# A change to a kernel

A Trainium2 kernel in raw Bass. Each change is traced through the code before it is run; then its result is given, and at the end why.

## The inputs

From the reference program:

~~~python
kernel_name = 'mk_seq_postln_d1_jaxref_r8_513749'
_drawn_inputs = setup_inputs
def setup_inputs(seed: int=0):
    np.random.seed(seed)
    _w = jnp.asarray
    def _L0_attn_setup():
        import jax, jax.numpy as jnp
        import numpy as np
        import math
        FEATURE_DIM = 128
        NUM_HEADS = 16
        HEAD_SIZE = FEATURE_DIM // NUM_HEADS
        key = jax.random.key(seed)
        ks = jax.random.split(key, 5)
        B, T, C = (4, 256, FEATURE_DIM)
        scale = 1.0 / math.sqrt(C)
        x = jax.random.normal(ks[0], (B, T, C), dtype=jnp.float32)
        W_qkv = jax.random.uniform(ks[1], (3 * C, C), jnp.float32, -scale, scale)
        b_qkv = jax.random.uniform(ks[2], (3 * C,), jnp.float32, -scale, scale)
        W_out = jax.random.uniform(ks[3], (C, C), jnp.float32, -scale, scale)
        b_out = jax.random.uniform(ks[4], (C,), jnp.float32, -scale, scale)
        return {'x': x, 'W_qkv': W_qkv, 'b_qkv': b_qkv, 'W_out': W_out, 'b_out': b_out}
    _L0_attn_in = _L0_attn_setup()
    def _L0_ffn_setup():
        import jax, jax.numpy as jnp
        import numpy as np
        NUM_EXPERTS = 8
        TOP_K = 2
        ROUTE_SCALE = 1.0
        DIM = 128
        HID = 128
        B, S = (2, 512)
        key = jax.random.key(seed)
        ks = jax.random.split(key, 9)
        sc = 0.05
        return {'x': jax.random.normal(ks[0], (B, S, DIM), dtype=jnp.float32), 'gate_w': jax.random.normal(ks[1], (NUM_EXPERTS, DIM), dtype=jnp.float32) * sc, 'w1': jax.random.normal(ks[2], (NUM_EXPERTS, HID, DIM), dtype=jnp.float32) * sc, 'w2': jax.random.normal(ks[3], (NUM_EXPERTS, DIM, HID), dtype=jnp.float32) * sc, 'w3': jax.random.normal(ks[4], (NUM_EXPERTS, HID, DIM), dtype=jnp.float32) * sc, 'sw1': jax.random.normal(ks[5], (HID, DIM), dtype=jnp.float32) * sc, 'sw2': jax.random.normal(ks[6], (DIM, HID), dtype=jnp.float32) * sc, 'sw3': jax.random.normal(ks[7], (HID, DIM), dtype=jnp.float32) * sc, 'expert_bias': jnp.zeros((NUM_EXPERTS,), dtype=jnp.float32)}
    _L0_ffn_in = _L0_ffn_setup()
    _d = {'L0_attn_x': _L0_attn_in['x'], 'L0_attn_W_qkv': _L0_attn_in['W_qkv'], 'L0_attn_b_qkv': _L0_attn_in['b_qkv'], 'L0_attn_W_out': _L0_attn_in['W_out'], 'L0_attn_b_out': _L0_attn_in['b_out'], 'L0_ffn_gate_w': _L0_ffn_in['gate_w'], 'L0_ffn_w1': _L0_ffn_in['w1'], 'L0_ffn_w2': _L0_ffn_in['w2'], 'L0_ffn_w3': _L0_ffn_in['w3'], 'L0_ffn_sw1': _L0_ffn_in['sw1'], 'L0_ffn_sw2': _L0_ffn_in['sw2'], 'L0_ffn_sw3': _L0_ffn_in['sw3'], 'L0_ffn_expert_bias': _L0_ffn_in['expert_bias']}
    _x0 = _d['L0_attn_x']
    _d['L0_attn_x'] = jax.random.normal(jax.random.fold_in(jax.random.key(seed), 1), (32, 256, 128), dtype=_x0.dtype)
    del _x0
    return _d
def setup_inputs(seed=0):
    import zlib
    import numpy as np
    out = dict(_drawn_inputs(seed))
    spreads = {'L0_ffn_expert_bias': (0.0, 0.31)}
    factors = {'L0_ffn_gate_w': 2.791}
    for name, (base, spread) in spreads.items():
        noise = np.random.default_rng([zlib.crc32(name.encode()), seed]).standard_normal(out[name].shape)
        drawn = base * np.exp(spread * noise) if base else spread * noise
        out[name] = jnp.asarray(drawn.astype(out[name].dtype))
    for name, factor in factors.items():
        out[name] = (out[name] * factor).astype(out[name].dtype)
    return out
~~~

## The kernel

This version passes the check below. Parts that the changes do not touch are left out, as marked.

~~~python
from contextlib import ExitStack
import numpy as np
import concourse.bass as bass
from concourse import mybir
ALU = mybir.AluOpType
ACT = mybir.ActivationFunctionType
AX_X = mybir.AxisListType.X
F32 = mybir.dt.float32
BF16 = mybir.dt.bfloat16
F32R = mybir.dt.float32r
P = 128
RING = 4
PARTS = 3
QPART = (0, 0, 0, 1, 1, 2)
KPART = (0, 1, 2, 0, 1, 0)
TWO_ONES = float(np.array([0x3F803F80], np.uint32).view(np.float32)[0])
HALF = 64
class Batch:
    def __init__(self, i, c, batches):
        self.i, self.c = i, c
        self.n = i * RING + c
        self.ring = c % RING
        self.looped = not isinstance(i, int)
        self.live = self.looped or 0 <= c < batches
    def later(self, k):
        assert not self.looped or self.c >= k
        return self.c >= k
    def count(self, per, more):
        assert per * self.c + more >= 0
        return self.i * (RING * per) + (per * self.c + more)
    def lap(self, per, more):
        return self.i * per + (per * (self.c // RING) + more)
def attention_moe_layer(nc, x, xT, wqT, wkT, wvT, bq, bk, bv, woT, bo, gateT, ebias, rank, w1T, w3T, w2T, out):
    C, N = xT.shape
    B = 32
    T = N // B
    NT = T // P
    D = 8
    H = C // D
    E = gateT.shape[1]
    NE = E + 1
    TILES = N // P
    SCALE = float(D) ** -0.5
    EPS = 1e-5
    G = 512
    GT = G // P
    GROUPS = N // G
    NC = len(QPART)
    ROWS = NC * D
    PAIRS = H // 2
    assert C == P and H == 16 and NT == 2 and ROWS + 2 <= HALF
    with ExitStack() as ctx:
        def sb(name, shape, dt=F32):
            return ctx.enter_context(nc.sbuf_tensor(name, shape, dt))
        def sem(name):
            return ctx.enter_context(nc.semaphore(name))
        q_parts_dram = nc.dram_tensor("q_parts_dram", [RING, H, D, NC, T], BF16, kind="Internal").ap()
        k_parts_dram = nc.dram_tensor("k_parts_dram", [RING, H, D, NC, T], BF16, kind="Internal").ap()
        x1_dram = nc.dram_tensor("x1_dram", [TILES, P, C], F32, kind="Internal").ap()
        route_dram = nc.dram_tensor("route_dram", [TILES, E, P], F32, kind="Internal").ap()
        wq_sb, wk_sb, wv_sb, wo_sb = (sb(n, [P, C]) for n in ("wq_sb", "wk_sb", "wv_sb", "wo_sb"))
        bq_sb, bk_sb, bqs = sb("bq_sb", [P, 1]), sb("bk_sb", [P, 1]), sb("bqs", [P, 1])
        bv_sb = sb("bv_sb", [P, 1])
        bo_sb = sb("bo_sb", [P, C])
        gate_sb = sb("gate_sb", [P, E])
        ebias_sb, rank_sb = sb("ebias_sb", [P, E]), sb("rank_sb", [P, E])
        w_hi, w_lo = ([sb(f"{part}_{n}", [P, NE, P], F32R) for n in ("w1", "w3", "w2")] for part in ("hi", "lo"))
        ident, ident_bf = sb("ident", [P, P]), sb("ident_bf", [P, P], BF16)
        minus_half, ones = sb("minus_half", [P, GT]), sb("ones", [P, NT, 2, PAIRS])
        x1T = sb("x1T", [P, N])
        logits = sb("logits", [P, TILES, E])
        xT_sb = [sb(f"xT_sb{r}", [P, T]) for r in range(RING)]
        x_sb = [sb(f"x_sb{r}", [P, NT, C]) for r in range(2)]
        q_stack = [sb(f"q_stack{r}", [P, PAIRS, T], BF16) for r in range(RING)]
        k_stack = [sb(f"k_stack{r}", [P, PAIRS, T], BF16) for r in range(RING)]
        v_aug = [sb(f"v_aug{r}", [P, 2 * NT, 2, 4, 32]) for r in range(RING)]
        negmax = [sb(f"negmax{r}", [P, NT, H]) for r in range(2)]
        qf, kf, rq, rk = (sb(n, [P, T]) for n in ("qf", "kf", "rq", "rk"))
# ... lines 79 to 85 stand in the diff
        attc = sb("attc", [P, T])
        x_bo = sb("x_bo", [P, NT, C])
        res = sb("res", [P, NT, C])
        stats, mv = sb("stats", [P, NT, 6]), sb("mv", [P, NT, 2])
# ... lines 90 to 104 stand in the diff
        max_in = [sem(f"max_in{r}") for r in range(RING)]
        v_set = sem("v_set")
        max_mm, max_red = sem("max_mm"), sem("max_red")
        max_hi_set, max_lo_set, max_T, max_rows_set = sem("max_hi_set"), sem("max_lo_set"), sem("max_T"), sem("max_rows_set")
        score_mm, exp_done = sem("score_mm"), sem("exp_done")
        av_mm, att_sb = sem("av_mm"), sem("att_sb")
        tok_T, recip_set, att_norm = sem("tok_T"), sem("recip_set"), sem("att_norm")
        back_T, attc_set = sem("back_T"), sem("attc_set")
        y_mm, xbo_set, res_set = sem("y_mm"), sem("xbo_set"), sem("res_set")
# ... lines 114 to 128 stand in the diff
        DVE_SCORES, DVE_FIRST, DVE_SECOND, DVE_WEIGHTS = (-2, 4), (-2, 10), (-1, 4), (-1, 10)
        ACT_ROUTE = 4
        assert EARLY // NT <= B - 7
        FIRST, LOOPS = 3, (B - 8) // RING
        def slots(engine, body):
            for s in range(-4, FIRST):
                body(Slot(0, s))
# ... lines 136 to 153 stand in the diff
        w2_whole = v_aug[0][:].rearrange("p j u g c -> p (j u g c)").rearrange("p (n c) -> p n c", c=P)
        x_hi, x_lo = ([sb(f"x_{part}{r}", [P, G], F32R) for r in range(2)] for part in ("hi", "lo"))
        hs_hi, hs_lo = ([sb(f"hs_{part}{r}", [P, G], F32R) for r in range(DEPTH)] for part in ("hi", "lo"))
        w_stage = [x1T[:, m * NE * P:(m + 1) * NE * P].rearrange("p (n c) -> p n c", n=NE) for m in range(3)]
        best = sb("best", [P, TILES])
        stats2, mv2 = sb("stats2", [P, GT, 6]), sb("mv2", [P, GT, 2])
        var_eps2, rstd2 = sb("var_eps2", [P, GT]), sb("rstd2", [P, GT])
        up1_ps, up3_ps, down_ps = banks[0:3], banks[3:6], banks[6:8]
        exp_logits, route_step, weights_T, weightsT_set = (sem(n) for n in ("exp_logits", "route_step", "weights_T", "weightsT_set"))
        route_out = [sem(f"route_out{n}") for n in range(2)]
        weight_in, x1_in = [sem(f"weight_in{e}") for e in range(E)], [sem(f"x1_in{r}") for r in range(2)]
        w2_in, w_hi_set, w_lo_set, x_hi_set, x_lo_set = (sem(n) for n in ("w2_in", "w_hi_set", "w_lo_set", "x_hi_set", "x_lo_set"))
        gated_set, up_mm, act_set, hid_set, square_set, hids_set, down_mm = (
            sem(n) for n in ("gated_set", "up_mm", "act_set", "hid_set", "square_set", "hids_set", "down_mm"))
        hs_hi_set, hs_lo_dve, hs_lo_pool = sem("hs_hi_set"), sem("hs_lo_dve"), sem("hs_lo_pool")
        outT_set, out_T, res2_set, stats2_set, mv2_set, eps2_set, rstd2_set, y_set, y_out = (
            sem(n) for n in ("outT_set", "out_T", "res2_set", "stats2_set", "mv2_set", "eps2_set", "rstd2_set",
# ... lines 171 to 210 left out
        def _(sp):
            sp.dma_start(wq_sb[:], wqT).then_inc(w_in, 16)
            def load(b):
# ... lines 214 to 225 left out
            def slot(t):
# ... lines 227 to 266 left out
                if b.live:
                    sp.wait_ge(split_step, b.count(6, 6))
                    for part in range(PARTS):
                        first, count = QPART.index(part), QPART.count(part)
# ... lines 271 to 301 left out
        def _(pool):
# ... lines 303 to 309 left out
            pool.tensor_copy(ident_bf[:], ident[:]).then_inc(consts_set, 1)
            def split_x(g, r):
                pool.wait_ge(x_hi_set, g + 1)
                pool.tensor_tensor(x_lo[r][:], x1T[:, bass.ds(g * G, G)], x_hi[r][:], ALU.subtract).then_inc(x_lo_set, 1)
            def slot(t):
# ... lines 315 to 317 left out
                if b.live:
                    negated = negmax[b.ring % 2][:].rearrange("p i (u g) -> p i u g", u=2)
                    two = max_two[b.ring % 2]
                    pool.wait_ge(max_red, b.count(H, H))
# ... lines 322 to 326 left out
                b = t.norm
                if b.live:
# ... lines 329 to 331 left out
                    if b.later(1):
                        pool.wait_ge(x1_T, b.count(1, 0))
                        pool.wait_ge(x1_kept, b.count(16, 0))
                b = t.tail
                if b.live:
                    if b.c == 0 and not b.looped:
                        pool.wait_ge(c_in, 16 * 8)
                    pool.wait_ge(x_in[b.ring], b.lap(16, 16))
                    if b.later(1):
                        pool.wait_ge(res_set, b.count(1, 0))
                    pool.tensor_tensor(x_bo[:], x_sb[b.ring % 2][:], bo_sb[:].unsqueeze(1).to_broadcast([P, NT, C]), ALU.add).then_inc(xbo_set, 1)
                b = t.norm
                if b.live:
# ... lines 345 to 352 stand in the diff
                    for full, rest, parts in ((qf, rq, q_parts[b.ring % 2]), (kf, rk, k_parts[b.ring % 2])):
                        pool.tensor_tensor(rest[:], full[:], parts[:, 0, :], ALU.subtract).then_inc(split_step, 1)
                        pool.tensor_tensor(parts[:, 1, :], full[:], parts[:, 0, :], ALU.subtract).then_inc(split_step, 1)
                    pool.wait_ge(split_step, b.count(6, 2))
                    pool.tensor_tensor(q_parts[b.ring % 2][:, 2, :], rq[:], q_parts[b.ring % 2][:, 1, :], ALU.subtract).then_inc(split_step, 1)
                    pool.wait_ge(split_step, b.count(6, 4))
                    pool.tensor_tensor(k_parts[b.ring % 2][:, 2, :], rk[:], k_parts[b.ring % 2][:, 1, :], ALU.subtract).then_inc(split_step, 1)
                    if b.c == RING and not b.looped:
# ... lines 361 to 366 stand in the diff
                n, g = (n, g) if n >= 0 else (n + NE, g - 1)
                pool.tensor_tensor(hs_lo[n % DEPTH][:], (hid_s if n else hid)[n % DEPTH], hs_hi[n % DEPTH][:], ALU.subtract).then_inc(hs_lo_pool, 1)
            def group(g, r):
                for n in range(NE):
                    if n:
# ... lines 372 to 374 left out
                        pool.wait_ge(square_set, g * E + n)
                        pool.tensor_tensor(hid_s[n % DEPTH], hid[n % DEPTH], weight2_b[n - 1],
# ... lines 377 to 392 left out
        def _(act_e):
            def split_x(g, r):
                if not isinstance(g, int) or g:
                    act_e.wait_ge(up_mm, (g - 1) * (2 * NE))
                nc.scalar.activation(x_hi[r][:], x1T[:, bass.ds(g * G, G)], ACT.Copy).then_inc(x_hi_set, 1)
            def load_constants():
                for dst, src in ((wo_sb, woT), (bo_sb, bo.to_broadcast([P, C])),
                                 (gate_sb, gateT), (ebias_sb, ebias.to_broadcast([P, E])), (rank_sb, rank.to_broadcast([P, E])),
                                 (w_stage[0], w1T), (w_stage[1], w3T), (w_stage[2], w2T)):
                    act_e.dma_start(dst[:], src).then_inc(c_in, 16)
                for head in range(H):
                    half, u, hh = head // 8, head // 4 % 2, head % 4
                    row = half * 64 + hh * 2 * D + u * D
                    act_e.dma_start(bv_sb[row:row + D, :], bv[0, 0:1, head * D:head * D + D].rearrange("o d -> d o")).then_inc(bv_in, 16)
            def slot(t):
                if not t.soft.looped and t.soft.c == B:
                    act_e.wait_ge(x1T_kept, G // T)
                    split_x(0, 0)
                if not t.soft.looped and t.soft.c == B + 1:
                    act_e.wait_ge(av_mm, 4 * B)
                    act_e.dma_start(w2_whole, w2T[:, 0:w2_whole.shape[1]]).then_inc(w2_in, 16)
                for h in range(H):
# ... lines 415 to 423 stand in the diff
                    b = t.tail
                    if b.live and h == ACT_ATT:
                        act_e.wait_ge(av_mm, b.count(4, 4))
                        if b.later(1):
                            act_e.wait_ge(tok_T, b.count(1, 0))
                        nc.scalar.activation(attT[:], av_ps[:].rearrange("p (a t) -> p a t", a=2), ACT.Copy).then_inc(att_sb, 1)
                    if b.live and h == ACT_ATTC:
                        act_e.wait_ge(back_T, b.count(1, 1))
                        if b.c == 0 and not b.looped:
# ... lines 433 to 446 stand in the diff
                        if b.later(RING):
                            act_e.wait_ge(av_mm, b.count(4, 4 * (1 - RING)))
                        elif not b.later(1):
                            act_e.wait_ge(v_clear, 2 * RING)
# ... lines 451 to 473 stand in the diff
                        act_e.wait_ge(c_in, 16 * 8)
                        for m in range(3):
                            nc.scalar.activation(w_hi[m][:], w_stage[m], ACT.Copy).then_inc(w_hi_set, 1)
            slots(act_e, slot)
            act_e.wait_ge(logits_set, B)
            nc.scalar.activation(scores[:, EARLY:TILES, :], logits[:, EARLY:TILES, :], ACT.Exp, scale=-1.0).then_inc(exp_logits, 1)
            def drain(g, r):
# ... lines 481 to 483 left out
                nc.scalar.activation(outT[:], down_ps[r][:], ACT.Copy).then_inc(outT_set, 1)
            def square(g, e):
                act_e.wait_ge(weight_in[e], g * 16 + 16)
                if past(g, 1):
                    act_e.wait_ge(hids_set, g * E + (e - E + 1))
                nc.scalar.activation(weight2_b[e], weight_b[e], ACT.Square).then_inc(square_set, 1)
            def high_part(g, n):
# ... lines 491 to 496 left out
                nc.scalar.activation(hs_hi[n % DEPTH][:], (hid_s if n % NE else hid)[n % DEPTH], ACT.Copy).then_inc(hs_hi_set, 1)
            act_e.wait_ge(x1T_kept, B)
            def group(g, r):
                for n in range(NE):
                    if n:
                        act_e.wait_ge(gated_set, g * E + n)
# ... lines 503 to 506 left out
                    nc.scalar.activation(act[n % DEPTH], gated[n % DEPTH] if n else up1_ps[0][:], ACT.Silu).then_inc(act_set, 1)
                    if n < E:
# ... lines 509 to 517 left out
            for n in range(HI_LAG):
                if (n - HI_LAG) % NE in SPLIT:
                    high_part(GROUPS, n - HI_LAG)
# ... lines 521 to 553 stand in the diff
                    pe.wait_ge(exp_done, b.count(H, 4 * quad + 4))
                if quad == 0 and j == 0:
                    pe.wait_ge(v_set, b.count(2, 2))
                    if b.later(1):
# ... lines 558 to 564 stand in the diff
                pe.matmul(ps[:], w_hi[m][:, n, :], hi[:], start=start, stop=False)
                pe.matmul(ps[:], w_lo[m][:, n, :], hi[:], start=False, stop=False)
                return pe.matmul(ps[:], w_hi[m][:, n, :], lo[:], start=False, stop=stop)
# ... lines 568 to 574 left out
            def routing_by_tile(ps, first, last, n):
                pe.wait_ge(route_step, n * ROUTE_STEPS)
                for c in range(first, last):
                    mm = pe.transpose(ps[:, c * P:(c + 1) * P], weights[:, CHUNK * c:CHUNK * (c + 1), :].rearrange("p a e -> p (a e)"), ident[:])
                mm.then_inc(weights_T, 1)
            def slot(t):
                if not t.soft.looped and t.soft.c == B:
                    pe.wait_ge(max_red, H * B)
                    routing_by_tile(max_ps[2], 0, CHUNKS - 1, 1)
                if not t.soft.looped and t.soft.c == B + 1:
                    pe.wait_ge(w_lo_set, 3)
                    pe.wait_ge(exp_done, H * B)
                    pe.wait_ge(att_sb, B)
# ... lines 588 to 687 stand in the diff
                    pe.wait_ge(res2_set, g - 1)
                if n % NE in WHOLE:
                    if n % NE:
# ... lines 691 to 699 left out
            def by_tokens(g, r):
                pe.wait_ge(outT_set, g)
                for i in range(GT):
                    mm = pe.transpose(down_ps[r][:, i * P:(i + 1) * P], outT[:, i * P:(i + 1) * P], ident[:])
                mm.then_inc(out_T, 1)
# ... lines 705 to 721 left out
        def _(dve):
# ... lines 723 to 760 left out
            def routing_to_sbuf(ps, first, last, n):
                dve.wait_ge(weights_T, n)
                nc.vector.tensor_copy(weightsT[:, first:last, :], ps[:, first * P:last * P].rearrange("p (c t) -> p c t", t=P)).then_inc(weightsT_set, 1)
            def slot(t):
                if not t.soft.looped and t.soft.c == B:
                    routing_to_sbuf(max_ps[2], 0, CHUNKS - 1, 1)
                for h in range(H):
                    if not t.soft.looped and (t.soft.c - B, h) == DVE_SCORES:
                        dve.wait_ge(c_in, 16 * 8)
                        dve.wait_ge(exp_logits, 1)
                        dve.wait_ge(score_mm, H * (B - 2))
                        biased_scores(0, EARLY)
                    if not t.soft.looped and (t.soft.c - B, h) == DVE_FIRST:
                        first_choice(0, EARLY)
                    if not t.soft.looped and (t.soft.c - B, h) == DVE_SECOND:
                        second_choice(0, EARLY)
                    if not t.soft.looped and (t.soft.c - B, h) == DVE_WEIGHTS:
                        weights_of_both(0, EARLY)
                    if t.norm.live and h == DVE_AGGR:
                        dve.wait_ge(stats_set, t.norm.count(NT, NT))
                    b = t.maxi
                    if b.live:
                        dve.wait_ge(max_mm, b.count(H, h + 1))
# ... lines 784 to 792 stand in the diff
                        dve.wait_ge(mv_set, b.count(NT, NT))
# ... lines 794 to 803 stand in the diff
                        if b.later(1):
                            prev = Batch(b.i, b.c - 1, B)
                            dve.wait_ge(max_in[prev.ring], prev.lap(32, 32))
                        nc.vector.tensor_copy(max_rows[:], max_rows_ps).then_inc(max_rows_set, 1)
# ... lines 808 to 829 stand in the diff
                e = n - 1
                dve.wait_ge(up_mm, g * (2 * NE) + (2 * n + 1))
                if past(g, 1) or n > DEPTH:
                    dve.wait_ge(act_set, done(g, n - DEPTH))
                dve.wait_ge(weight_in[e], g * 16 + 16)
                nc.vector.tensor_tensor(gated[n % DEPTH], up1_ps[n % DEPTH][:], weight_b[e], ALU.mult).then_inc(gated_set, 1)
            def hidden(g, n):
# ... lines 837 to 840 left out
                elif n > DEPTH or past(g, 1):
# ... lines 842 to 848 left out
            def stats_of(g, r):
# ... lines 850 to 856 left out
                nc.vector.tensor_tensor(res2[:], down_ps[r][:].rearrange("p (i c) -> p i c", i=GT), x1_sb[r][:], ALU.add).then_inc(res2_set, 1)
                dve.wait_ge(res2_set, g)
                for i in range(GT):
                    nc.vector.bn_stats(stats2[:, i, :], res2[:, i, :]).then_inc(stats2_set, 1)
            def aggregate(g):
# ... lines 862 to 866 left out
                nc.vector.tensor_scalar(var_eps2[:], mv2[:, :, 1], EPS, None, ALU.add).then_inc(eps2_set, 1)
            def norm(g):
# ... lines 869 to 912 left out
def kernel(**inputs):
# ... lines 914 to 917 left out
    C = x.shape[-1]
    D, P_ = 8, 128
    H = C // D
    E = a["L0_ffn_gate_w"].shape[0]
# ... lines 922 to 953 left out
~~~

## The check

Each version is built for the chip and then run in the instruction-level simulator with its race detector on. The run must end, and the outputs must be finite and agree with the reference within bounds. A version can fail by a data race, a semaphore race, a deadlock, NaN or inf, wrong values, a read of memory that it has not written, or a refusal by the build. The simulator fills memory that was never written with NaN and refuses most reads of bytes that still belong to an earlier tile.

## Change 1, to the kernel above

~~~diff
--- before.py
+++ after.py
@@ -79,7 +79,7 @@
         q_parts, k_parts = ([sb(f"{n}{r}", [P, PARTS, T], BF16) for r in range(2)] for n in ("q_parts", "k_parts"))
         max_two = [sb(f"max_two{r}", [P, NT, 2, 2, PAIRS], BF16) for r in range(2)]
         max_rows = sb("max_rows", [2 * H, T], BF16)
-        probs = [sb(f"probs{r}", [P, NT, T]) for r in range(8)]
+        probs = [sb(f"probs{r}", [P, NT, T]) for r in range(H)]
         attT = sb("attT", [P, 2, T])
         recip_sum = sb("recip_sum", [P, 8 * NT, 2])
         att_tok = sb("att_tok", [P, 8 * NT, 2, D])
@@ -90,15 +90,15 @@
         var_eps, rstd = sb("var_eps", [P, NT]), sb("rstd", [P, NT])
         x1_new, x1T_new = sb("x1_new", [P, NT, C]), sb("x1T_new", [P, T])
         banks = [ctx.enter_context(nc.psum_tensor(f"bank{n}", [P, 512], F32)) for n in range(8)]
-        max_ps, score_ps, av_ps = banks[0:3], banks[3:5], banks[5]
-        misc_act, misc_dve = banks[6], banks[7]
-        max_rows_ps = misc_dve[0:2 * H, T:2 * T].bitcast(BF16)[:, 0:T]
+        max_ps, score_ps, av_ps, misc = banks[0:3], banks[3:6], banks[6], banks[7]
+        max_rows_ps = misc[0:2 * H, 0:T].bitcast(BF16)[:, 0:T]
+        gate_ps = misc[:, T:T + NT * E].rearrange("p (i e) -> p i e", i=NT)
         wv_in, bv_in = sem("wv_in"), sem("bv_in")
         w_in, xT_in, x_in = sem("w_in"), [sem(f"xT_in{r}") for r in range(RING)], [sem(f"x_in{r}") for r in range(RING)]
         c_in = sem("c_in")
         k_ones, v_clear, consts_set = sem("k_ones"), sem("v_clear"), sem("consts_set")
         bqs_set = sem("bqs_set")
-        qk_mm, v_mm = sem("qk_mm"), sem("v_mm")
+        q_mm, k_mm, v_mm = sem("q_mm"), sem("k_mm"), sem("v_mm")
         qk_f = sem("qk_f")
         split_step, parts_out = sem("split_step"), sem("parts_out")
         stack_in = [sem(f"stack_in{r}") for r in range(RING)]
@@ -114,15 +114,15 @@
         stats_set, mv_set, eps_set, rstd_set = sem("stats_set"), sem("mv_set"), sem("eps_set"), sem("rstd_set")
         x1_set, x1_kept, x1_T, x1T_set, x1T_kept = (sem(n) for n in ("x1_set", "x1_kept", "x1_T", "x1T_set", "x1T_kept"))
         gate_mm, logits_set = sem("gate_mm"), sem("logits_set")
-        MAX_BANK = [h % 3 for h in range(H - 1)] + [1]
-        MAX_BACK = [next(d for d in range(1, H) if MAX_BANK[(h - d) % H] == MAX_BANK[h]) for h in range(H)]
+        BANK = [h % 3 for h in range(H - 1)] + [1]
+        BACK = [next(d for d in range(1, H) if BANK[(h - d) % H] == BANK[h]) for h in range(H)]
         class Slot:
             def __init__(self, i, s):
-                self.load, self.proj, self.stack, self.maxi, self.neg, self.soft, self.tail, self.norm = (
-                    Batch(i, s + k, B) for k in (5, 4, 3, 2, 1, 0, -1, -2))
-        PE_MAX, PE_V, PE_X1T, PE_TOK, PE_QK, PE_GATE, PE_BACK, PE_Y = 1, 5, 6, 8, 7, 11, 12, 15
-        DVE_AGGR, DVE_MAX, DVE_TOK, DVE_GATE, DVE_RES = 1, 2, 9, 12, 15
-        ACT_ATT, ACT_X1T, ACT_V, ACT_Q, ACT_K, ACT_ATTC = 2, 6, 6, 8, 9, 13
+                self.load, self.proj, self.stack, self.maxi, self.neg, self.soft, self.tail, self.norm, self.gated = (
+                    Batch(i, s + k, B) for k in (5, 4, 3, 2, 1, 0, -1, -2, -3))
+        PE_Y, PE_MAX, PE_V, PE_Q, PE_K, PE_TOK, PE_X1T, PE_BACK = range(PAIRS)
+        DVE_RES, DVE_AGGR, DVE_MAX, DVE_TOK = 1, 2, 3, 11
+        ACT_ATT, ACT_V, ACT_Q, ACT_K, ACT_X1T, ACT_ATTC = 4, 5, 7, 9, 13, 15
         CHUNK = P // E
         CHUNKS = TILES // CHUNK
         EARLY = (CHUNKS - 1) * CHUNK
@@ -136,18 +136,18 @@
             with engine.Fori(0, LOOPS) as i:
                 for s in range(FIRST, FIRST + RING):
                     body(Slot(i, s))
-            for s in range(FIRST + RING * LOOPS, B + 2):
+            for s in range(FIRST + RING * LOOPS, B + 3):
                 body(Slot(0, s))
         DEPTH = 3
         LAG, HID_LAG, LO_LAG, HI_LAG, POOL_LAG = 4, 1, 3, 1, 1
         places = [stack[:].rearrange("p h t -> p (h t)").bitcast(F32)[:, n * G:(n + 1) * G]
-                  for stack in q_stack + k_stack for n in range(PAIRS * T // 2 // G)]
-        places += [sb(f"place{n}", [P, G])[:] for n in range(16)]
+                  for stack in q_stack[:2] + k_stack[:2] + q_stack[2:] + k_stack[2:] for n in range(PAIRS * T // 2 // G)]
+        places += [sb(f"place{n}", [P, G])[:] for n in range(8)]
         def take(count):
             return [places.pop(0) for _ in range(count)]
         scores, biased, equal, weights, first_sel = (v.rearrange("p (a e) -> p a e", e=E) for v in take(5))
         gated, act, hid, hid_s = (take(DEPTH) for _ in range(4))
-        weight_b, weight2_b = [v[:].rearrange("p j t -> p (j t)") for v in probs], take(E)
+        weight_b, weight2_b = ([v[:].rearrange("p j t -> p (j t)") for v in probs[n:n + E]] for n in (0, E))
         weightsT, outT, y_sb, res2 = take(4)
         weightsT, y_sb, res2 = (v.rearrange("p (a c) -> p a c", c=P) for v in (weightsT, y_sb, res2))
         x1_sb = [v.rearrange("p (a c) -> p a c", c=P) for v in take(2)]
@@ -345,8 +345,6 @@
                     for i in range(NT):
                         pool.tensor_scalar(x1_new[:, i, :], res[:, i, :], mv[:, i, 0:1], rstd[:, i:i + 1],
                                            ALU.subtract, ALU.mult).then_inc(x1_set, 1)
-                    pool.wait_ge(x1T_set, b.count(1, 1))
-                    pool.tensor_copy(x1T[:, bass.ds(b.n * T, T)], x1T_new[:]).then_inc(x1T_kept, 1)
                 b = t.proj
                 if b.live:
                     pool.wait_ge(qk_f, b.count(4, 4))
@@ -361,6 +359,10 @@
                         for m in range(3):
                             pool.wait_ge(w_hi_set, m + 1)
                             pool.tensor_tensor(w_lo[m][:], w_stage[m], w_hi[m][:], ALU.subtract).then_inc(w_lo_set, 1)
+                b = t.norm
+                if b.live:
+                    pool.wait_ge(x1T_set, b.count(1, 1))
+                    pool.tensor_copy(x1T[:, bass.ds(b.n * T, T)], x1T_new[:]).then_inc(x1T_kept, 1)
             slots(pool, slot)
             def low_part(g, n):
                 pool.wait_ge(hs_hi_set, split_done(g, n))
@@ -415,9 +417,9 @@
                     b = t.soft
                     if b.live:
                         act_e.wait_ge(score_mm, b.count(H, h + 1))
-                        if h % 4 == 0 and b.later(1) or h >= 8 and h % 4 == 0:
-                            act_e.wait_ge(av_mm, b.count(4, h // 4 - 1))
-                        nc.scalar.activation(probs[h % 8][:], score_ps[h % 2][:].rearrange("p (j t) -> p j t", j=NT), ACT.Exp).then_inc(exp_done, 1)
+                        if h % 4 == 0 and b.later(1):
+                            act_e.wait_ge(av_mm, b.count(4, h // 4 - 3))
+                        nc.scalar.activation(probs[h][:], score_ps[BANK[h]][:].rearrange("p (j t) -> p j t", j=NT), ACT.Exp).then_inc(exp_done, 1)
                     if not b.looped and b.c == B - 3 and h == ACT_ROUTE:
                         act_e.wait_ge(logits_set, EARLY // NT)
                         nc.scalar.activation(scores[:, 0:EARLY, :], logits[:, 0:EARLY, :], ACT.Exp, scale=-1.0).then_inc(exp_logits, 1)
@@ -433,14 +435,14 @@
                             act_e.wait_ge(bv_in, 16 * H)
                         if b.later(1):
                             act_e.wait_ge(y_mm, b.count(1, 0))
-                        nc.scalar.activation(attc[:], misc_act[:, 0:T], ACT.Identity, bias=bv_sb[:, 0:1]).then_inc(attc_set, 1)
+                        nc.scalar.activation(attc[:], misc[:, 0:T], ACT.Identity, bias=bv_sb[:, 0:1]).then_inc(attc_set, 1)
                     b = t.norm
                     if b.live and h == ACT_X1T:
                         act_e.wait_ge(x1_T, b.count(1, 1))
                         if b.later(1):
                             act_e.wait_ge(gate_mm, b.count(1, 0))
                             act_e.wait_ge(x1T_kept, b.count(1, 0))
-                        nc.scalar.activation(x1T_new[:], misc_act[:, 0:T], ACT.Copy).then_inc(x1T_set, 1)
+                        nc.scalar.activation(x1T_new[:], misc[:, 0:T], ACT.Copy).then_inc(x1T_set, 1)
                     b = t.stack
                     if b.live and h == ACT_V:
                         act_e.wait_ge(v_mm, b.count(1, 1))
@@ -451,23 +453,24 @@
                         for u in range(2):
                             nc.scalar.activation(
                                 v_aug[b.ring][:, :, u, :, D * u:D * u + D],
-                                misc_dve[:, 0:T].rearrange("p (a u g d) -> p a u g d", u=2, g=4, d=D)[:, :, u], ACT.Copy).then_inc(v_set, 1)
+                                misc[:, 0:T].rearrange("p (a u g d) -> p a u g d", u=2, g=4, d=D)[:, :, u], ACT.Copy).then_inc(v_set, 1)
                     b = t.proj
                     if b.live and h == ACT_Q:
                         if b.c == 0 and not b.looped:
                             act_e.wait_ge(w_in, 16 * 4)
                             nc.scalar.activation(bqs[:], bq_sb[:], ACT.Copy, scale=SCALE).then_inc(bqs_set, 1)
                             act_e.wait_ge(bqs_set, 1)
-                        act_e.wait_ge(qk_mm, b.count(1, 1))
+                        act_e.wait_ge(q_mm, b.count(1, 1))
                         if b.later(1):
                             act_e.wait_ge(split_step, b.count(6, 0))
                         if b.later(2):
                             act_e.wait_ge(parts_out, b.count(96, -96))
-                        nc.scalar.activation(qf[:], misc_act[:, 0:T], ACT.Identity, bias=bqs[:, 0:1], scale=SCALE).then_inc(qk_f, 1)
-                        nc.scalar.activation(q_parts[b.ring % 2][:, 0, :], misc_act[:, 0:T], ACT.Identity, bias=bqs[:, 0:1], scale=SCALE).then_inc(qk_f, 1)
+                        nc.scalar.activation(qf[:], misc[:, 0:T], ACT.Identity, bias=bqs[:, 0:1], scale=SCALE).then_inc(qk_f, 1)
+                        nc.scalar.activation(q_parts[b.ring % 2][:, 0, :], misc[:, 0:T], ACT.Identity, bias=bqs[:, 0:1], scale=SCALE).then_inc(qk_f, 1)
                     if b.live and h == ACT_K:
-                        nc.scalar.activation(kf[:], misc_act[:, T:2 * T], ACT.Identity, bias=bk_sb[:, 0:1]).then_inc(qk_f, 1)
-                        nc.scalar.activation(k_parts[b.ring % 2][:, 0, :], misc_act[:, T:2 * T], ACT.Identity, bias=bk_sb[:, 0:1]).then_inc(qk_f, 1)
+                        act_e.wait_ge(k_mm, b.count(1, 1))
+                        nc.scalar.activation(kf[:], misc[:, 0:T], ACT.Identity, bias=bk_sb[:, 0:1]).then_inc(qk_f, 1)
+                        nc.scalar.activation(k_parts[b.ring % 2][:, 0, :], misc[:, 0:T], ACT.Identity, bias=bk_sb[:, 0:1]).then_inc(qk_f, 1)
                         if b.c == 0 and not b.looped:
                             load_constants()
                     if b.live and h == 12 and b.c == RING and not b.looped:
@@ -521,33 +524,29 @@
             drain(GROUPS, 1)
         @block.tensor
         def _(pe):
-            def both_scores(shifted, ahead, h):
+            def shifted_scores(b, h, j):
+                if j == 0 and h == 0:
+                    pe.wait_ge(max_in[b.ring], b.lap(32, 32))
+                    if b.c == 0 and not b.looped:
+                        pe.wait_ge(c_in, 16 * 8)
+                if j == 0 and (b.later(1) or h >= BACK[h]):
+                    pe.wait_ge(exp_done, b.count(H, h + 1 - BACK[h]))
+                first, last = HALF * (h % 2), HALF * (h % 2) + ROWS + 2
+                mm = pe.matmul(score_ps[BANK[h]][:, j * T:(j + 1) * T], k_stack[b.ring][first:last, h // 2, j * P:(j + 1) * P],
+                               q_stack[b.ring][first:last, h // 2, :], start=True, stop=True)
+                if j == NT - 1:
+                    mm.then_inc(score_mm, 1)
+            def row_maxima_scores(b, h, i):
+                if i == 0 and h == 0:
+                    pe.wait_ge(stack_in[b.ring], b.lap(64, 64))
+                if i == 0 and (b.later(1) or h >= BACK[h]):
+                    pe.wait_ge(max_red, b.count(H, h + 1 - BACK[h]))
                 other = 1 - h % 2
-                if shifted.live:
-                    if h == 0:
-                        pe.wait_ge(max_in[shifted.ring], shifted.lap(32, 32))
-                        if shifted.c == 0 and not shifted.looped:
-                            pe.wait_ge(c_in, 16 * 8)
-                    if shifted.later(1) or h >= 2:
-                        pe.wait_ge(exp_done, shifted.count(H, h - 1))
-                if ahead.live:
-                    if h == 0:
-                        pe.wait_ge(stack_in[ahead.ring], ahead.lap(64, 64))
-                    if ahead.later(1) or h >= MAX_BACK[h]:
-                        pe.wait_ge(max_red, ahead.count(H, h + 1 - MAX_BACK[h]))
-                for n in range(NT):
-                    if shifted.live:
-                        first, last = HALF * (h % 2), HALF * (h % 2) + ROWS + 2
-                        mm = pe.matmul(score_ps[h % 2][:, n * T:(n + 1) * T], k_stack[shifted.ring][first:last, h // 2, n * P:(n + 1) * P],
-                                       q_stack[shifted.ring][first:last, h // 2, :], start=True, stop=True)
-                        if n == NT - 1:
-                            mm.then_inc(score_mm, 1)
-                    if ahead.live:
-                        first, last = HALF * other, HALF * other + ROWS
-                        mm = pe.matmul(max_ps[MAX_BANK[h]][:, n * T:(n + 1) * T], q_stack[ahead.ring][first:last, h // 2, n * P:(n + 1) * P],
-                                       k_stack[ahead.ring][first:last, h // 2, :], start=True, stop=True)
-                        if n == NT - 1:
-                            mm.then_inc(max_mm, 1)
+                first, last = HALF * other, HALF * other + ROWS
+                mm = pe.matmul(max_ps[BANK[h]][:, i * T:(i + 1) * T], q_stack[b.ring][first:last, h // 2, i * P:(i + 1) * P],
+                               k_stack[b.ring][first:last, h // 2, :], start=True, stop=True)
+                if i == NT - 1:
+                    mm.then_inc(max_mm, 1)
             def values(b, quad, j):
                 half, u = quad // 2, quad % 2
                 if j == 0:
@@ -558,7 +557,7 @@
                         pe.wait_ge(att_sb, b.count(1, 0))
                 for hh in range(4):
                     mm = pe.matmul(av_ps[32 * hh:32 * hh + 32, half * T:(half + 1) * T], v_aug[b.ring][:, 2 * j + half, u, hh, :],
-                                   probs[4 * (quad % 2) + hh][:, j, :], start=(u == 0 and j == 0), stop=(u == 1 and j == 1))
+                                   probs[4 * quad + hh][:, j, :], start=(u == 0 and j == 0), stop=(u == 1 and j == 1))
                 if j == 1:
                     mm.then_inc(av_mm, 1)
             def product(ps, m, n, hi, lo, start=True, stop=True):
@@ -588,100 +587,106 @@
                     pe.wait_ge(weightsT_set, 1)
                     for n in range(EARLY_UPS):
                         up(0, n, 0)
-                for h in range(H):
-                    if t.maxi.live or t.soft.live:
-                        both_scores(t.soft, t.maxi, h)
+                for p in range(PAIRS):
+                    for h in (2 * p, 2 * p + 1):
+                        for n in range(NT):
+                            if t.soft.live:
+                                shifted_scores(t.soft, h, n)
+                            if t.maxi.live:
+                                row_maxima_scores(t.maxi, h, n)
+                    if t.soft.live and p >= 3:
+                        values(t.soft, (p - 3) // 2, (p - 3) % 2)
+                    if t.tail.live and p == 0:
+                        values(t.tail, 2, 1)
+                    if t.tail.live and p == 1:
+                        values(t.tail, 3, 0)
+                        values(t.tail, 3, 1)
+                    b = t.gated
+                    if b.live and p == PE_Y:
+                        pe.wait_ge(x1T_set, b.count(1, 1))
+                        if t.norm.live:
+                            pe.wait_ge(attc_set, t.norm.count(1, 1))
+                        for i in range(NT):
+                            mm = pe.matmul(gate_ps[:, i, :], x1T_new[:, i * P:(i + 1) * P], gate_sb[:], start=True, stop=True)
+                        mm.then_inc(gate_mm, 1)
+                    b = t.norm
+                    if b.live and p == PE_Y:
+                        pe.wait_ge(attc_set, b.count(1, 1))
+                        for i in range(NT):
+                            mm = pe.matmul(misc[:, i * P:(i + 1) * P], attc[:, i * P:(i + 1) * P], wo_sb[:], start=True, stop=True)
+                        mm.then_inc(y_mm, 1)
                     b = t.neg
-                    if b.live and h == PE_MAX:
+                    if b.live and p == PE_MAX:
                         pe.wait_ge(max_lo_set, b.count(1, 1))
-                        if t.tail.live and t.tail.later(1):
-                            pe.wait_ge(res_set, t.tail.count(1, 0))
+                        if t.norm.live:
+                            pe.wait_ge(res_set, t.norm.count(1, 1))
+                        elif t.stack.live:
+                            pe.wait_ge(qk_f, t.stack.count(4, 4))
                         if b.c == 0 and not b.looped:
                             pe.wait_ge(consts_set, 5)
                         for i in range(NT):
                             mm = pe.transpose(max_rows_ps[:, i * P:(i + 1) * P],
                                               max_two[b.ring % 2][:, i].rearrange("p u m g -> p (u m g)"), ident_bf[:])
                         mm.then_inc(max_T, 1)
-                    if t.tail.live and h in (1, 2):
-                        values(t.tail, 3, h - 1)
-                    if t.soft.live and h >= 5 and (h - 5) % 4 < 2:
-                        values(t.soft, (h - 5) // 4, (h - 5) % 4)
                     b = t.stack
-                    if b.live and h == PE_V:
+                    if b.live and p == PE_V:
                         if b.c == 0 and not b.looped:
                             pe.wait_ge(wv_in, 16)
                         pe.wait_ge(xT_in[b.ring], b.lap(16, 16))
                         if t.neg.live:
                             pe.wait_ge(max_rows_set, t.neg.count(1, 1))
-                        elif b.later(1):
-                            pe.wait_ge(v_set, b.count(2, 0))
+                        else:
+                            pe.wait_ge(qk_f, b.count(4, 4))
                         for i in range(NT):
-                            mm = pe.matmul(misc_dve[:, i * P:(i + 1) * P], xT_sb[b.ring][:, i * P:(i + 1) * P], wv_sb[:], start=True, stop=True)
+                            mm = pe.matmul(misc[:, i * P:(i + 1) * P], xT_sb[b.ring][:, i * P:(i + 1) * P], wv_sb[:], start=True, stop=True)
                         mm.then_inc(v_mm, 1)
-                    b = t.norm
-                    if b.live and h == PE_X1T:
-                        pe.wait_ge(x1_set, b.count(2, 2))
-                        pe.wait_ge(attc_set, b.count(1, 1))
-                        for i in range(NT):
-                            mm = pe.transpose(misc_act[:, i * P:(i + 1) * P], x1_new[:, i, :], ident[:])
-                        mm.then_inc(x1_T, 1)
-                    b = t.tail
-                    if b.live and h == PE_TOK:
-                        pe.wait_ge(att_sb, b.count(1, 1))
-                        if t.neg.live:
-                            pe.wait_ge(max_rows_set, t.neg.count(1, 1))
+                    b = t.proj
+                    if b.live and p == PE_Q:
+                        if b.c == 0 and not b.looped:
+                            pe.wait_ge(w_in, 16 * 4)
+                        pe.wait_ge(xT_in[b.ring], b.lap(16, 16))
                         if t.stack.live:
                             pe.wait_ge(v_set, t.stack.count(2, 2))
-                        if t.norm.live:
+                        pe.matmul(misc[:, 0:T], wq_sb[:], xT_sb[b.ring][:], start=True, stop=True).then_inc(q_mm, 1)
+                    if b.live and p == PE_K:
+                        pe.wait_ge(qk_f, b.count(4, 2))
+                        pe.matmul(misc[:, 0:T], wk_sb[:], xT_sb[b.ring][:], start=True, stop=True).then_inc(k_mm, 1)
+                    b = t.tail
+                    if b.live and p == PE_TOK:
+                        pe.wait_ge(att_sb, b.count(1, 1))
+                        if t.proj.live:
+                            pe.wait_ge(qk_f, t.proj.count(4, 4))
+                        elif t.stack.live:
+                            pe.wait_ge(v_set, t.stack.count(2, 2))
+                        elif t.neg.live:
+                            pe.wait_ge(max_rows_set, t.neg.count(1, 1))
+                        elif t.norm.live:
                             pe.wait_ge(res_set, t.norm.count(1, 1))
                         for i in range(NT):
                             for half in range(2):
-                                mm = pe.transpose(misc_dve[:, (2 * i + half) * P:(2 * i + half + 1) * P],
+                                mm = pe.transpose(misc[:, (2 * i + half) * P:(2 * i + half + 1) * P],
                                                   attT[:, half, i * P:(i + 1) * P], ident[:])
                         mm.then_inc(tok_T, 1)
-                    b = t.proj
-                    if b.live and h == PE_QK:
-                        if b.c == 0 and not b.looped:
-                            pe.wait_ge(w_in, 16 * 4)
-                        pe.wait_ge(xT_in[b.ring], b.lap(16, 16))
-                        if b.later(1):
-                            pe.wait_ge(qk_f, b.count(4, 0))
-                        if t.tail.live and t.tail.later(1):
-                            pe.wait_ge(attc_set, t.tail.count(1, 0))
-                        if t.norm.live:
-                            pe.wait_ge(x1T_set, t.norm.count(1, 1))
-                        pe.matmul(misc_act[:, 0:T], wq_sb[:], xT_sb[b.ring][:], start=True, stop=True)
-                        pe.matmul(misc_act[:, T:2 * T], wk_sb[:], xT_sb[b.ring][:], start=True, stop=True).then_inc(qk_mm, 1)
                     b = t.norm
-                    if b.live and h == PE_GATE:
-                        pe.wait_ge(x1T_set, b.count(1, 1))
+                    if b.live and p == PE_X1T:
+                        pe.wait_ge(x1_set, b.count(2, 2))
                         if t.tail.live:
                             pe.wait_ge(att_norm, t.tail.count(1, 1))
-                        pe.wait_ge(res_set, b.count(1, 1))
                         for i in range(NT):
-                            mm = pe.matmul(misc_dve[:, i * E:(i + 1) * E], x1T_new[:, i * P:(i + 1) * P], gate_sb[:], start=True, stop=True)
-                        mm.then_inc(gate_mm, 1)
+                            mm = pe.transpose(misc[:, i * P:(i + 1) * P], x1_new[:, i, :], ident[:])
+                        mm.then_inc(x1_T, 1)
                     b = t.tail
-                    if b.live and h == PE_BACK:
+                    if b.live and p == PE_BACK:
                         pe.wait_ge(att_norm, b.count(1, 1))
-                        if t.proj.live:
-                            pe.wait_ge(qk_f, t.proj.count(4, 4))
                         if t.norm.live:
                             pe.wait_ge(x1T_set, t.norm.count(1, 1))
                         for i in range(NT):
-                            mm = pe.transpose(misc_act[:, i * P:(i + 1) * P],
+                            mm = pe.transpose(misc[:, i * P:(i + 1) * P],
                                               att_tok[:, 8 * i:8 * i + 8].rearrange("p a u d -> p (a u d)"), ident[:])
                         mm.then_inc(back_T, 1)
-                    if b.live and h == PE_Y:
-                        pe.wait_ge(attc_set, b.count(1, 1))
-                        pe.wait_ge(att_norm, b.count(1, 1))
-                        if t.norm.live:
-                            pe.wait_ge(logits_set, t.norm.count(1, 1))
-                        for i in range(NT):
-                            mm = pe.matmul(misc_dve[:, i * P:(i + 1) * P], attc[:, i * P:(i + 1) * P], wo_sb[:], start=True, stop=True)
-                        mm.then_inc(y_mm, 1)
             slots(pe, slot)
             pe.wait_ge(w2_in, 16)
+            pe.wait_ge(logits_set, B)
             pe.wait_ge(x1T_kept, B)
             def down(g, n, r):
                 if n == 0 and past(g, 2):
@@ -784,9 +789,24 @@
                         if h == 0 and b.later(2):
                             dve.wait_ge(max_lo_set, b.count(1, -1))
                         column = PAIRS * (1 - h % 2) + h // 2
-                        nc.vector.tensor_reduce(negmax[b.ring % 2][:, :, column], max_ps[MAX_BANK[h]][:].rearrange("p (i s) -> p i s", i=NT),
+                        nc.vector.tensor_reduce(negmax[b.ring % 2][:, :, column], max_ps[BANK[h]][:].rearrange("p (i s) -> p i s", i=NT),
                                                 AX_X, ALU.max, negate=True).then_inc(max_red, 1)
+                    b = t.gated
+                    if b.live and h == DVE_RES:
+                        dve.wait_ge(gate_mm, b.count(1, 1))
+                        if t.norm.live:
+                            dve.wait_ge(y_mm, t.norm.count(1, 1))
+                        nc.vector.tensor_copy(logits[:, bass.ds(b.n * NT, NT), :], gate_ps).then_inc(logits_set, 1)
                     b = t.norm
+                    if b.live and h == DVE_RES:
+                        dve.wait_ge(y_mm, b.count(1, 1))
+                        dve.wait_ge(xbo_set, b.count(1, 1))
+                        if b.later(1):
+                            dve.wait_ge(x1_set, b.count(2, 0))
+                        nc.vector.tensor_tensor(res[:], misc[:, 0:T].rearrange("p (i c) -> p i c", i=NT), x_bo[:], ALU.add).then_inc(res_set, 1)
+                        dve.wait_ge(res_set, b.count(1, 1))
+                        for i in range(NT):
+                            nc.vector.bn_stats(stats[:, i, :], res[:, i, :]).then_inc(stats_set, 1)
                     if b.live and h == DVE_AGGR:
                         for i in range(NT):
                             nc.vector.bn_aggr(mv[:, i, :], stats[:, i, :]).then_inc(mv_set, 1)
@@ -794,10 +814,6 @@
                         if b.later(1):
                             dve.wait_ge(rstd_set, b.count(1, 0))
                         nc.vector.tensor_scalar(var_eps[:], mv[:, :, 1], EPS, None, ALU.add).then_inc(eps_set, 1)
-                    if b.live and h == DVE_GATE:
-                        dve.wait_ge(gate_mm, b.count(1, 1))
-                        nc.vector.tensor_copy(logits[:, bass.ds(b.n * NT, NT), :],
-                                              misc_dve[:, 0:NT * E].rearrange("p (i e) -> p i e", i=NT)).then_inc(logits_set, 1)
                     b = t.neg
                     if b.live and h == DVE_MAX:
                         dve.wait_ge(max_T, b.count(1, 1))
@@ -808,22 +824,13 @@
                     b = t.tail
                     if b.live and h == DVE_TOK:
                         dve.wait_ge(tok_T, b.count(1, 1))
-                        v = misc_dve[:].rearrange("p (a w) -> p a w", w=32)
+                        v = misc[:].rearrange("p (a w) -> p a w", w=32)
                         nc.vector.reciprocal(recip_sum[:], v[:, :, 2 * D:2 * D + 2]).then_inc(recip_set, 1)
                         dve.wait_ge(recip_set, b.count(1, 1))
                         if b.later(1):
                             dve.wait_ge(back_T, b.count(1, 0))
                         nc.vector.tensor_tensor(att_tok[:], v[:, :, 0:2 * D].rearrange("p a (u d) -> p a u d", u=2),
                                                 recip_sum[:].unsqueeze(3).to_broadcast([P, 8 * NT, 2, D]), ALU.mult).then_inc(att_norm, 1)
-                    if b.live and h == DVE_RES:
-                        dve.wait_ge(y_mm, b.count(1, 1))
-                        dve.wait_ge(xbo_set, b.count(1, 1))
-                        if t.norm.live:
-                            dve.wait_ge(x1_set, t.norm.count(2, 2))
-                        nc.vector.tensor_tensor(res[:], misc_dve[:, 0:T].rearrange("p (i c) -> p i c", i=NT), x_bo[:], ALU.add).then_inc(res_set, 1)
-                        dve.wait_ge(res_set, b.count(1, 1))
-                        for i in range(NT):
-                            nc.vector.bn_stats(stats[:, i, :], res[:, i, :]).then_inc(stats_set, 1)
             slots(dve, slot)
             dve.wait_ge(x1T_kept, B)
             def weigh(g, n):
~~~

### Trace

1. The diff, hunk by hunk.
 - `probs` grows to 16 buffers.
 - Banks: `score_ps` is 3-5, `av_ps` 6, `misc` 7. `gate_ps` is columns 256-271 of bank 7; `max_rows_ps` moves to its column 0.
 - `qk_mm` is split into `q_mm` and `k_mm`.
 - `MAX_BANK`/`MAX_BACK` become `BANK`/`BACK`. A `gated` stage (s-3) and new slot positions appear.
 - `slots` runs to s = B+2. `places` is reordered and has 8 own buffers; `weight2_b` lies in probs 8-15.
 - Pool: the copy into `x1T` follows the split.
 - ACT: new waits for exp and K; all evacuations read `misc`.
 - PE: paired heads, values later, gate and y at the start of a slot, one shared bank.
 - DVE: res, stats and logits at h=1.

2. Space. `probs` adds 8 x 2 KiB and `places` loses 8 x 2 KiB, so the sum is unchanged. Stacks give 8*256/2/512 = 2 places each, 16 in all, plus 8 = 24. The takes are 5+12+4+2 = 23.

3. Slot ranges. `LOOPS` = 6, so the loop covers s = 3..26. `gated` has c = 0 at s = 3 and calls no `later`; `norm` has c = 1, so `later(1)` holds. The last slot is s = 34: gated is batch 31 and norm is dead. All 32 logits updates happen.

4. Score banks. `BANK` is 0,1,2,...,2 for h=0..14, then 1. `BACK` for h=0,1,2 is 4,2,4; then 3, and 2 for h=15. At h=0 the wait is `exp_done` 16c-3, which covers head 12, the last on bank 0. At h=1 it is 16c, covering head 15. In batch 0, h=3 waits for 1. Every reuse follows its exp.

5. `probs` reuse. PE order is quad 0 at p3,p4; quad 1 at p5,p6; quad 2 j=0 at p7; quad 2 j=1 at the next p0; quad 3 at p1. Before head 4q, ACT waits `av_mm` 4c+q-3, which is quad q of batch c-1. Could this block? Exp 8 needs next-slot p0 and exp 12 needs p1. PE passes both, needing of the exps only those of the previous batch and, for head 3, exp 0, whose quad was finished at p4. There is no cycle.

6. AV accumulation. `start` comes at (u=0, j=0) of each half. Quad 2's start clears bits when half 0 is already complete, and no other matmul enters bank 6 before quad 3 ends. Quad 0 waits `att_sb` for the prior batch, given at ACT h=4 from `av_mm` at p1. PE's heads 6 and 7 before that need exps 3 and 4 only, and exp 4 precedes the evacuation.

7. Bank 7, in PE order within a middle slot:
 - p0 gate waits `x1T_set` (gated) and `attc_set` (norm), so the previous BACK has been read; y waits `attc_set`.
 - p1 maxima wait `res_set` (norm).
 - p2 V waits `max_rows_set`.
 - p3 Q waits `v_set` 2c+2.
 - p4 K waits `qk_f` 4c+2, so both Q reads are done.
 - p5 TOK waits `qk_f` 4c+4.
 - p6 X1T waits `att_norm`; the reciprocal finished before it through `recip_set`.
 - p7 BACK waits `x1T_set`.
 Each write follows the last read.

8. Start of the pipeline. s=-4 has only proj 0. s=-3: V waits `qk_f.count(4,4)` of stack 0, the previous K. s=-1: maxima of batch 0, norm dead, so the wait is `qk_f` of stack batch 2, which was projected in the slot before. s=1: TOK of batch 0 waits for proj's K and BACK for `att_norm`. s=2: y waits `attc_set` 1.

9. End. s=28: proj is dead and TOK waits `v_set` of stack 31. s=29,30: `max_rows_set`. s=31,32: `res_set`. s=33: X1T with tail dead waits `x1_set`, which depends on res. s=34: gate waits `x1T_set` 32. Afterwards `pe.wait_ge(logits_set, B)` precedes use of bank 7 as `down_ps`.

10. Does anything order the logits copy before the p1 write? PE waits only `res_set`. The copy comes before the res addition on DVE, and the Trainium skill's PSUM page gives VectorE as a strict FIFO. The VectorE page has the next op start after the pipe empties, but warns of exceptions for an op that is not held and of stale data between same-engine ops. Here the copy only reads PSUM before a later whole addition over 256 columns; its read precedes the addition's completion. DVE also waits `y_mm` before reading `gate_ps`, so y's writes cannot meet it. The narrowest ordering in the change appears closed by queue order.

11. DVE and PE progress. DVE h=1 needs head 1's maxima, then gate and y, all issued at p0. PE p1 needs head 0's reduction, then `res_set` and `max_lo_set`; Pool produces the latter from reductions of the previous slot. DVE h=3 gets `max_T` from p1. DVE h=11 gets `tok_T` from p5, which needs ACT h=9, and that exp needs a score from p4. ACT h=7 and h=9 get Q and K from p3 and p4; ACT h=13 and h=15 get transposes from p6 and p7.

12. Pool. The moved copy waits `x1T_set` after the split; the transpose needs `x1_set`, issued before the split, so no cycle forms. ACT h=13 needs the previous batch's `x1T_kept` and `gate_mm`, the latter from this slot's p0. `w_stage` lies in `x1T`; it is consumed at s=0 and first overwritten at s=2.

13. Other reuse. `res` waits `x1_set` 2c, so Pool has read the old value and the old `mv`. `x_bo` for tail waits `res_set` c, given at h=1. `attc` waits `y_mm` c, from p0. `v_aug` for batch c waits `av_mm` 4c-12, quad 3 of batch c-4, given at p1 before V at p2.

14. Routing places. scores and biased are in `q_stack0`, equal and weights in `q_stack1`, first_sel in `k_stack0`. ACT writes scores in slot 29 after score 5 of batch 29, so batch 28 is done; it needs `logits_set` 24, and gated is by then batch 26. DVE waits `score_mm` 480, covering batches 28 and 29. Is the weightsT written at soft B safe? Its index is 18, an own buffer.

15. Second phase. Early ups at s=33 use banks 0, 1, 3 and 4, after `max_red` and `exp_done` of 512. ACT itself waited `av_mm` 4B before squaring into probs 8-15. The SP lines that load `weight_b` are left out; probs 0-7 become free no later than before.

16. Weighing. No cycle, stale read or unordered bank access was found. The riskiest access is the logits read in bank 7 against the maxima transpose, closed by DVE order and `res_set`. A pass is forecast, with residual risk there and in omitted SP lines.

Verdict before the run: it passes the check (chance of passing: 84 in 100).

### Result

The version passed the check. It also gave the right result on a Trainium2 chip.

## Why change 1 passed

A near version failed with a data race:

~~~text
RaceCondition: Single-core race (core 0)
WRITE(q_stack2) without proper synchronization with prior op READ(q_stack2) which is PE instruction #3490, but this WRITE is only synchronized with PE instructions through #3488.
Prior Instruction I-5442 :  PE Matmult out=[dt.float32@bank4_set+256:[[512, 128], [1, 256]]] in=[dt.bfloat16@q_stack2_set+512:[[2048, 50], [1, 256]], dt.bfloat16@k_stack2_set+640:[[2048, 50], [1, 128]]] start_tensor_calc=True stop_tensor_calc=True tile_size=(64, 128) tile_position=(0, 0)  update:S[score_mm]++1
[cut]
~~~

From that version to this one:

~~~diff
--- before.py
+++ after.py
@@ -142,5 +142,5 @@
         LAG, HID_LAG, LO_LAG, HI_LAG, POOL_LAG = 4, 1, 3, 1, 1
         places = [stack[:].rearrange("p h t -> p (h t)").bitcast(F32)[:, n * G:(n + 1) * G]
-                  for stack in q_stack + k_stack for n in range(PAIRS * T // 2 // G)]
+                  for stack in q_stack[:2] + k_stack[:2] + q_stack[2:] + k_stack[2:] for n in range(PAIRS * T // 2 // G)]
         places += [sb(f"place{n}", [P, G])[:] for n in range(8)]
         def take(count):
~~~

The easiest place to break was routing scratch laid over attention stacks before the last batches finish. Each stack holds 8*256/2/512 = 2 places, and the first `take(5)` holds `scores`, `biased`, `equal`, `weights` and `first_sel`. Early routing on DVE starts in slot 30 behind `dve.wait_ge(score_mm, H * (B - 2))`, which is 480. That count covers batches up to 29, so by that wait alone only rings 0 and 1 are free.

The passing order `q_stack[:2] + k_stack[:2] + ...` puts `first_sel` in `k_stack0`. The near version used `q_stack + k_stack`, which put it in `q_stack2`, the ring of batch 30.

The message's read fits batch 30, head 4, j = 1: bank4 is `score_ps[BANK[4]]`, offset 512 is pair 2, and 640 is 512+128. The writer is not named. It is likely `first_choice(0, EARLY)` at `DVE_FIRST`, slot 30, h = 10. DVE's latest PE wait there is `max_T`, raised at p = 1. Head 4's two matmuls come next on PE, which fits "only synchronized with PE instructions through #3488" against #3490.

The rule comes from the code and the message: scratch may reuse part of a stack only if the writer's waits cover the last matmul that reads that part.

The trace in hindsight. The forecast was right. Step 14 decided it: it placed `first_sel` in `k_stack0` and tied 480 to batches 28 and 29. It did not remark that the old order would have reached `q_stack2`. The kernel before the change had that order too, but there DVE waited for `tok_T` at h = 9, ahead of `DVE_FIRST`, and PE raised it after head 8, past the heads 0 to 7 that read the half of `q_stack2` under `first_sel`. The change moved `DVE_TOK` to 11, behind `DVE_FIRST`.

Step 1 is false in "all evacuations read `misc`": ACT still evacuates `attT` from `av_ps`. Step 14 is false in "Its index is 18": counted from 0 as `place0` is, `weightsT` is `places[17]` (5+12 taken before it), still an own buffer. Step 8 is false in "s=-4 has only proj 0": `load` is batch 1 there and live.

The bodies of `first_choice` and the other routing helpers are left out, so step 14 assumed where they write. Step 15 rested on omitted SP lines for probs 0-7. The pass and the right chip result settle step 10's doubt only for the runs made.

To carry over. When scratch views are carved from ring buffers and the list they are taken from is changed, or a wait ahead of their first writer moves, map each view to its ring and check that the first writer's waits cover the last matmul that reads the part of that ring under the view.
